# A change to a kernel

A Trainium2 kernel in Tile for eight cores. Each change is traced through the code before it is run; then its result is given, and at the end why.

## The inputs

From the reference program:

~~~python
kernel_name = 'mk_rec_standalone_d1_rec_cafcfc'
_drawn_inputs = setup_float32
def setup_float32(seed: int = 0):
    np.random.seed(seed)
    _w = jnp.asarray
    def _rec_inputs():
        import jax
        import jax.numpy as jnp
        _rk = jax.random.key(0)
        r_cin_inputs = 7.22013e-05 + 1.00017 * jax.random.normal(jax.random.fold_in(_rk, 1), (1024, 32, 64), jnp.float32)
        return r_cin_inputs
    r_cin_inputs = _rec_inputs()
    def _L0_rec_setup():
        import jax, jax.numpy as jnp
        import numpy as np
        FIELD = 32
        DIM = 64
        LAYER_SIZE = (128, 128)
        def _cin(x, weights, biases):
            B, F, D = x.shape
            hidden = x
            finals = []
            n_layers = len(weights)
            for i, (w, b) in enumerate(zip(weights, biases)):
                size = w.shape[0]
                z = jnp.einsum('bhd,bfd->bhfd', hidden, x).reshape(B, hidden.shape[1] * F, D)
                y = jnp.einsum('bcd,oc->bod', z, w) + b[None, :, None]
                y = jax.nn.relu(y)
                if i != n_layers - 1:
                    hidden, direct = (y[:, :size // 2, :], y[:, size // 2:, :])
                else:
                    direct = y
                finals.append(direct)
            return jnp.concatenate(finals, axis=1).sum(-1)
        key = jax.random.key(0)
        ks = jax.random.split(key, 5)
        B = 4096
        x = jax.random.normal(ks[0], (B, FIELD, DIM), dtype=jnp.float32)
        field_nums = [FIELD]
        params = {}
        for i, size in enumerate(LAYER_SIZE):
            in_ch = field_nums[-1] * field_nums[0]
            fan = 1.0 / np.sqrt(in_ch)
            params[f'w{i}'] = jax.random.uniform(ks[1 + 2 * i % 4], (size, in_ch), minval=-fan, maxval=fan, dtype=jnp.float32)
            params[f'b{i}'] = jax.random.uniform(ks[2 + 2 * i % 4], (size,), minval=-fan, maxval=fan, dtype=jnp.float32)
            field_nums.append(size // 2)
        return {'cin_inputs': x, 'w0': params['w0'], 'b0': params['b0'], 'w1': params['w1'], 'b1': params['b1']}
    _L0_rec_all = _L0_rec_setup()
    _L0_rec_in = {k: v for k, v in _L0_rec_all.items() if k in ('w0', 'b0', 'w1', 'b1', )}
    del _L0_rec_all
    return {
        "r_cin_inputs": r_cin_inputs,
        "L0_rec_w0": _L0_rec_in["w0"],
        "L0_rec_b0": _L0_rec_in["b0"],
        "L0_rec_w1": _L0_rec_in["w1"],
        "L0_rec_b1": _L0_rec_in["b1"],
    }
def setup_float32(seed=0):
    import zlib
    import numpy as np
    out = dict(_drawn_inputs(seed))
    spreads = {}
    factors = {}
    for name, (base, spread) in spreads.items():
        noise = np.random.default_rng([zlib.crc32(name.encode()), seed]).standard_normal(out[name].shape)
        drawn = base * np.exp(spread * noise) if base else spread * noise
        out[name] = jnp.asarray(drawn.astype(out[name].dtype))
    for name, factor in factors.items():
        out[name] = (out[name] * factor).astype(out[name].dtype)
    return out
def setup_inputs():
    return {k: jnp.asarray(v).astype(jnp.bfloat16) for k, v in setup_float32(0).items()}
~~~

## The kernel

This version passes the check below.

~~~python
import concourse.bass as bass
import concourse.tile as tile
from concourse import mybir
from concourse.masks import make_identity
ACT = mybir.ActivationFunctionType
ALU = mybir.AluOpType
ENG = mybir.EngineType
BF = mybir.dt.bfloat16
F32 = mybir.dt.float32
F = 32
D = 64
BLK = 512
HALF = 64
NR = [4, 4, 8, 16, 16, 8, 4, 4]
R0 = [sum(NR[:u]) for u in range(len(NR))]
NE = 56
def input_shard_spec():
    return {"r_cin_inputs": (("core_a", "core_b", "hbm"), None, None)}
def view(t, offset, dims):
    return bass.AP(t.tensor, t.offset + offset, dims)
def pitch(t):
    return t.ap[0][0]
def pieces(u):
    n = max(1, NR[u] // 8)
    return n, NR[u] * D // n
def kernel(tc, ins, outs):
    nc = tc.nc
    x = ins["r_cin_inputs"]
    w0, b0 = ins["L0_rec_w0"], ins["L0_rec_b0"]
    w1, b1 = ins["L0_rec_w1"], ins["L0_rec_b1"]
    out = outs[0]
    with (
        nc.allow_low_precision(reason="the sum over d stays fp32 in the engine; its one store is the bf16 output"),
        tc.sbuf_pool(name="const", bufs=1) as cst,
        tc.sbuf_pool(name="xa", bufs=2) as xa,
        tc.sbuf_pool(name="z", bufs=2) as zp,
        tc.sbuf_pool(name="h", bufs=2) as hp,
        tc.psum_pool(name="ps1", bufs=2) as ps1,
        tc.psum_pool(name="ps2", bufs=2) as ps2,
        tc.psum_pool(name="pst", bufs=2) as pst,
        tc.tile_pool(name="dram", bufs=1, space=bass.MemoryType.DRAM) as dram,
        tc.manual_schedule(engines={ENG.SP, ENG.PE, ENG.Activation, ENG.DVE, ENG.Pool}),
    ):
        scratch, loads, squares, prods, hiddens, hid, direct = {}, {}, {}, {}, {}, {}, {}
        def spread(u, engines):
            n = NR[u]
            xd = dram.tile([48, 2, n * D], BF, name="xd%d" % u)
            eng = iter(engines)
            for f0, fn in ((0, 32), (32, 16)):
                for h in range(2):
                    r0 = HALF * h + R0[u]
                    next(eng).dma_start(
                        out=xd[f0:f0 + fn, h, :].rearrange("f (b d) -> f b d", d=D),
                        in_=x[r0:r0 + n, 0:fn, :].rearrange("b f d -> f b d"))
            scratch[u] = xd
        def load(u, engines):
            W = NR[u] * D
            xd = scratch[u][:].rearrange("f h n -> f (h n)")
            row = pitch(xd)
            A = xa.tile([128, 2, W], BF, name="A%d" % u, tag="A", bufs=3)
            B = xa.tile([128, 4, 2, W], BF, name="B%d" % u, tag="B", bufs=3)
            eng = iter(engines)
            next(eng).dma_start(out=A[:].rearrange("p h n -> p (h n)"),
                                in_=view(xd, 0, [[row, F], [0, 4], [1, 2 * W]]))
            for k in range(4):
                next(eng).dma_start(out=B[:, k].rearrange("p h n -> p (h n)"),
                                    in_=view(xd, (4 * k + 1) * row, [[row, F], [row, 4], [1, 2 * W]]))
            n, w = pieces(u)
            XQ = xa.tile([128, BLK], BF, name="XQ")
            SQ = xa.tile([128, BLK], BF, name="SQ")
            next(eng).dma_start(out=XQ[0:64 * n, 0:w],
                                in_=view(xd, 0, [[w, 2 * n], [row, F], [1, w]]))
            loads[u] = A, B
            squares[u] = XQ, SQ
        def square(u):
            XQ, SQ = squares[u]
            n, w = pieces(u)
            nc.scalar.activation(SQ[0:64 * n, 0:w], XQ[0:64 * n, 0:w], ACT.Square)
        def products1(u, fine=False):
            A, B = loads[u]
            n, w = pieces(u)
            prods[u] = []
            for i in range(n):
                z = zp.tile([128, 4, 2, w], BF, name="z1", tag="z1", bufs=3)
                cols = slice(w * i, w * i + w)
                for k0, kn in ([(k, 1) for k in range(4)] if fine else [(0, 4)]):
                    nc.vector.tensor_tensor(
                        out=z[:, k0:k0 + kn],
                        in0=A[:, :, cols].unsqueeze(1).to_broadcast([128, kn, 2, w]),
                        in1=B[:, k0:k0 + kn, :, cols], op=ALU.mult)
                prods[u].append(z)
        def matmuls1(u):
            SQ = squares[u][1]
            n, w = pieces(u)
            psH = [ps1.tile([128, BLK], F32, name="psH") for i in range(n)]
            psD = [ps1.tile([128, BLK], F32, name="psD") for i in range(n)]
            for i in range(n):
                for k in range(4):
                    for half, pp in ((0, psH[i]), (1, psD[i])):
                        for h in range(2):
                            nc.tensor.matmul(
                                pp[64 * h:64 * h + 64, 0:w],
                                lhsT=w0T[:, k, 64 * half:64 * half + 64],
                                rhs=prods[u][i][:, k, h, :], start=(k == 0), stop=False,
                                tile_position=(0, 64 * h))
            for half, ps in ((0, psH), (1, psD)):
                for q in range(2 * n):
                    h, i = divmod(q, n)
                    nc.tensor.matmul(
                        ps[i][64 * h:64 * h + 64, 0:w],
                        lhsT=w0T[32 * q:32 * q + 32, 4, 64 * half:64 * half + 64],
                        rhs=SQ[32 * q:32 * q + 32, 0:w], start=False, stop=True,
                        tile_position=(32 * q, 64 * h))
            direct[u] = psD
            hiddens[u] = psH
        def relu1(u, i):
            n, w = pieces(u)
            Hs = hp.tile([128, w], BF, name="Hs", tag="Hs", bufs=3)
            nc.scalar.activation(Hs[:], hiddens[u][i][:, 0:w], ACT.Relu, bias=b0h[:])
            hid[u, i] = Hs
        def replicate(u, i, engines):
            n, w = pieces(u)
            hv = hid[u, i][:]
            ph = pitch(hv)
            H = hp.tile([128, 2, 4, w], BF, name="H", tag="H", bufs=4)
            eng = iter(engines)
            for h in range(2):
                for t, row, f0, fn in ((0, 0, 0, 32), (1, 32, 0, 32), (2, 16, 0, 32),
                                       (3, 48, 0, 16), (3, 0, 16, 16)):
                    next(eng).dma_start(
                        out=H[4 * f0:4 * (f0 + fn), h, t, :],
                        in_=view(hv, (64 * h + row) * ph, [[ph, fn], [0, 4], [1, w]]))
            hid[u, i] = H
        def sums(acc, rows, bias, r, col):
            junk = hp.tile([128, BLK], BF, name="junk", bufs=1)
            for j in range(rows):
                nc.scalar.activation(
                    junk[:, D * j:D * j + D], acc[:, D * j:D * j + D], ACT.Relu, bias=bias[:],
                    accum_out=r[:, col + j:col + j + 1])
        def column(u, i):
            n, w = pieces(u)
            c = R0[u] + (w // D) * i
            return (1, c - NE) if c >= NE else (0, c)
        def sums1(u, i):
            n, w = pieces(u)
            late, col = column(u, i)
            sums(direct[u][i], w // D, b0d, res1[late], col)
        def layer2(u, i, h, fine=False):
            A, B = loads[u]
            n, w = pieces(u)
            acc = ps2.tile([128, BLK], F32, name="acc")
            for t in (0, 2):
                z = zp.tile([128, 2, 4, w], BF, name="z2", tag="z2", bufs=5)
                for t0, tn in ((0, 1), (1, 1)) if fine else ((0, 2),):
                    nc.vector.tensor_tensor(
                        out=z[:, t0:t0 + tn],
                        in0=hid[u, i][:, h, t + t0:t + t0 + tn, :].unsqueeze(2).to_broadcast([128, tn, 4, w]),
                        in1=B[:, :, h, w * i:w * i + w].unsqueeze(1).to_broadcast([128, tn, 4, w]), op=ALU.mult)
                for tt in range(2):
                    for k in range(4):
                        c = 4 * (t + tt) + k
                        nc.tensor.matmul(acc[:, 0:w], lhsT=w1T[:, c, :], rhs=z[:, tt, k, :],
                                         start=(c == 0), stop=(c == 15))
            late, col = column(u, i)
            return lambda: sums(acc, w // D, b1t, res2[late][:, h], col)
        def transposed(r1, r2, rows, name):
            pt = pst.tile([rows, 3, 128], BF, name="pt")
            nc.tensor.transpose(pt[:, 0, :], r1[:], ident[:])
            for h in range(2):
                nc.tensor.transpose(pt[:, 1 + h, :], r2[:, h, :], ident[:])
            return pt
        def gather(pt, rows, r0, name, copy):
            mine = cst.tile([rows, 2, 192], BF, name="mine" + name)
            copy(mine[:, :, 0:64], pt[:, 0, :].rearrange("p (h o) -> p h o", h=2))
            copy(mine[:, :, 64:192], pt[:, 1:3, :])
            every = cst.tile([rows, 8, 2, 192], BF, name="every" + name)
            with tc.collective(replica_groups=[list(range(8))], shared_outs=[every[:]], sems=1) as cc:
                (recv,) = cc.sems
                cc.remote_dma_broadcast_einops(
                    every[:].rearrange("p r h o -> p r (h o)"), mine[:].rearrange("p h o -> p (h o)"),
                    remote_sem=recv, repeat="R p f -> S p R f")
                cc.wait_inc(recv, 16, acquire=[every[:]])
            nc.sync.dma_start(
                out=out.rearrange("(rh b) o -> b rh o", b=HALF)[r0:r0 + rows],
                in_=every[:].rearrange("p r h o -> p (r h) o"))
        def act_copy(o, i):
            nc.scalar.activation(o, i, ACT.Copy)
        S, P, C = nc.sync, nc.gpsimd, nc.scalar
        spread(0, (S, C, P, S))
        w0s = cst.tile([128, F, F], BF, name="w0s")
        C.dma_start(out=w0s[:].rearrange("o h f -> o (h f)"), in_=w0[:, :])
        w1s = cst.tile([128, 2 * F, F], BF, name="w1s")
        P.dma_start(out=w1s[:].rearrange("o h f -> o (h f)"), in_=w1[:, :])
        spread(1, (S, S, S, S))
        warm = cst.tile([128, 1], F32, name="warm")
        nc.vector.memset(warm[:], 0.0)
        act_copy(warm[:], warm[:])
        ident = cst.tile([128, 128], BF, name="ident")
        make_identity(nc, ident[:])
        load(0, (C, S, C, S, C, S))
        b0h = cst.tile([128, 1], BF, name="b0h")
        b0d = cst.tile([128, 1], BF, name="b0d")
        b1t = cst.tile([128, 1], BF, name="b1t")
        P.dma_start(out=b0h[0:64, :], in_=b0[0:64].unsqueeze(1))
        P.dma_start(out=b0h[64:128, :], in_=b0[0:64].unsqueeze(1))
        P.dma_start(out=b0d[0:64, :], in_=b0[64:128].unsqueeze(1))
        P.dma_start(out=b0d[64:128, :], in_=b0[64:128].unsqueeze(1))
        P.dma_start(out=b1t[:, :], in_=b1[:].unsqueeze(1))
        spread(2, (P,) * 4)
        load(1, (S,) * 6)
        w0e = zp.tile([128, F, 48], BF, name="w0e", tag="z2", bufs=5)
        w0f = w0s[:].rearrange("o h f -> o f h")
        nc.vector.tensor_add(out=w0e[:, :, 0:32], in0=w0s[:], in1=w0f)
        nc.vector.tensor_add(out=w0e[:, :, 32:48], in0=w0s[:, :, 0:16], in1=w0f[:, :, 0:16])
        we, p0 = w0e[:], pitch(w0e[:])
        twice = view(we, 16, [[p0, 128], [49, F]])
        nc.vector.tensor_scalar_mul(twice, twice, 0.5)
        w0g = cst.tile([128, 5, 128], BF, name="w0g")
        nc.vector.tensor_copy(w0g[:, 0:4].rearrange("o k (f q) -> o k f q", q=4),
                              view(we, 1, [[p0, 128], [4, 4], [49, F], [1, 4]]))
        nc.vector.tensor_copy(w0g[:, 4].rearrange("o (q f) -> o q f", q=4),
                              view(w0s[:], 0, [[pitch(w0s[:]), 128], [0, 4], [F + 1, F]]))
        w0T = cst.tile([128, 5, 128], BF, name="w0T")
        pt0 = pst.tile([128, 8, 128], BF, name="pt")
        for k in range(5):
            nc.tensor.transpose(pt0[:, k, :], w0g[:, k], ident[:])
        act_copy(w0T[:], pt0[:, 0:5, :])
        square(0)
        products1(0, fine=True)
        w1e = zp.tile([128, 2 * F, 48], BF, name="w1e", tag="z2", bufs=5)
        nc.vector.tensor_copy(w1e[:, :, 0:32], w1s[:])
        nc.vector.tensor_copy(w1e[:, :, 32:48], w1s[:, :, 0:16])
        p1 = pitch(w1e[:])
        w1g = zp.tile([128, 16, 128], BF, name="w1g", tag="z2", bufs=5)
        w1T = cst.tile([128, 16, 128], BF, name="w1T")
        for t, row, f0, fn in ((0, 0, 0, 32), (1, 32, 0, 32), (2, 16, 0, 32), (3, 48, 0, 16), (3, 0, 16, 16)):
            nc.vector.tensor_copy(
                w1g[:, 4 * t:4 * t + 4].rearrange("o k (f q) -> o k f q", q=4)[:, :, f0:f0 + fn],
                view(w1e[:], 48 * row + f0 + 1, [[p1, 128], [4, 4], [49, fn], [1, 4]]))
        res1 = [cst.tile([128, NE], BF, name="res1e"), cst.tile([128, HALF - NE], BF, name="res1l")]
        res2 = [cst.tile([128, 2, NE], BF, name="res2e"), cst.tile([128, 2, HALF - NE], BF, name="res2l")]
        matmuls1(0)
        relu1(0, 0)
        replicate(0, 0, (S, C, S, C, S, C, S, C, S, C))
        for t in range(2):
            pt = pst.tile([128, 8, 128], BF, name="pt")
            for k in range(8):
                nc.tensor.transpose(pt[:, k, :], w1g[:, 8 * t + k], ident[:])
            act_copy(w1T[:, 8 * t:8 * t + 8, :], pt[:])
        products1(1)
        square(1)
        matmuls1(1)
        relu1(1, 0)
        load(2, (S,) * 6)
        replicate(1, 0, (P,) * 10)
        spread(3, (P,) * 4)
        sums1(0, 0)
        products1(2)
        square(2)
        matmuls1(2)
        relu1(2, 0)
        load(3, (S,) * 6)
        replicate(2, 0, (S,) * 10)
        spread(4, (P,) * 4)
        sums1(1, 0)
        s = layer2(0, 0, 0, True); s()
        s = layer2(0, 0, 1); s()
        sums1(2, 0)
        s = layer2(1, 0, 0); s()
        s = layer2(1, 0, 1); s()
        square(3)
        s = layer2(2, 0, 0)
        products1(3)
        s()
        matmuls1(3)
        relu1(3, 0)
        relu1(3, 1)
        replicate(3, 0, (S, S, P, P, P, S, S, P, P, P))
        replicate(3, 1, (S, S, P, P, P, S, S, P, P, P))
        load(4, (S,) * 6)
        spread(5, (P,) * 4)
        s = layer2(2, 0, 1); s()
        sums1(3, 0)
        s = layer2(3, 0, 0); s()
        sums1(3, 1)
        s = layer2(3, 0, 1); s()
        square(4)
        s = layer2(3, 1, 0)
        products1(4)
        s()
        matmuls1(4)
        relu1(4, 0)
        relu1(4, 1)
        replicate(4, 0, (S, S, P, P, P, S, S, P, P, P))
        replicate(4, 1, (S, S, P, P, P, S, S, P, P, P))
        load(5, (S,) * 6)
        spread(6, (P,) * 4)
        spread(7, (P,) * 4)
        s = layer2(3, 1, 1); s()
        sums1(4, 0)
        s = layer2(4, 0, 0); s()
        sums1(4, 1)
        square(5)
        s = layer2(4, 0, 1)
        products1(5)
        s()
        matmuls1(5)
        relu1(5, 0)
        replicate(5, 0, (S, S, P, P, P, S, S, P, P, P))
        load(6, (S,) * 6)
        load(7, (S,) * 6)
        s = layer2(4, 1, 0); s()
        sums1(5, 0)
        square(6)
        s = layer2(4, 1, 1)
        products1(6)
        s()
        matmuls1(6)
        relu1(6, 0)
        replicate(6, 0, (S, S, P, P, P, S, S, P, P, P))
        square(7)
        s = layer2(5, 0, 0)
        products1(7)
        s()
        matmuls1(7)
        relu1(7, 0)
        replicate(7, 0, (S, S, P, P, P, S, S, P, P, P))
        s = layer2(5, 0, 1); s()
        sums1(6, 0)
        sums1(7, 0)
        s = layer2(6, 0, 0)
        pt = transposed(res1[0], res2[0], NE, "e")
        gather(pt, NE, 0, "e", act_copy)
        s()
        s = layer2(6, 0, 1); s()
        s = layer2(7, 0, 0); s()
        s = layer2(7, 0, 1); s()
        pt = transposed(res1[1], res2[1], HALF - NE, "l")
        gather(pt, HALF - NE, NE, "l", nc.vector.tensor_copy)
~~~

## The check

Each version is built for the chip and then run in the instruction-level simulator with its race detector on. The run must end, and the outputs must be finite and agree with the reference within bounds. A version can fail by a data race, a semaphore race, a deadlock, NaN or inf, wrong values, a read of memory that it has not written, or a refusal by the build. The simulator fills memory that was never written with NaN and refuses most reads of bytes that still belong to an earlier tile. Tile gives a tile its slot at its first write; tiles of one tag take their slots in the order in which the code first writes them, while other ready work may be reordered; a deadlock over slots is found when the kernel is built. The race detector takes semaphore waits and drains, with what follows from them, as order. Queue order serves between TensorE's matmuls and transposes, except in the row-tile case below; on another engine it does not order a compute instruction's write after an earlier compute instruction's read, whatever the distance. It also counts as data races, when nothing orders them, two engines on one PSUM bank and 32-partition quadrant, reads included; two matmuls from different row tiles of one tiling mode into one bank and quadrant; and two Pool instructions in which different Q7 cores both read or both write the same 16 partitions, the cores being counted from each operand's start partition. A wait on an engine's compute instruction covers its earlier compute instructions. Most reads of SBUF or PSUM bytes last written under another tensor's name are refused, padding included.

## Change 1, to the kernel above

~~~diff
--- before.py
+++ after.py
@@ -11,9 +11,9 @@
 D = 64
 BLK = 512
 HALF = 64
-NR = [4, 4, 8, 16, 16, 8, 4, 4]
+NR = [4, 8, 8, 16, 16, 8, 4]
 R0 = [sum(NR[:u]) for u in range(len(NR))]
-NE = 56
+NE = 52
 def input_shard_spec():
     return {"r_cin_inputs": (("core_a", "core_b", "hbm"), None, None)}
 def view(t, offset, dims):
@@ -115,21 +115,22 @@
             hiddens[u] = psH
         def relu1(u, i):
             n, w = pieces(u)
-            Hs = hp.tile([128, w], BF, name="Hs", tag="Hs", bufs=3)
-            nc.scalar.activation(Hs[:], hiddens[u][i][:, 0:w], ACT.Relu, bias=b0h[:])
+            Hs = hp.tile([64, 2, w], BF, name="Hs", tag="Hs", bufs=3)
+            for h in range(2):
+                p = slice(64 * h, 64 * h + 64)
+                nc.scalar.activation(Hs[:, h], hiddens[u][i][p, 0:w], ACT.Relu, bias=b0h[p])
             hid[u, i] = Hs
         def replicate(u, i, engines):
             n, w = pieces(u)
-            hv = hid[u, i][:]
+            hv = hid[u, i][:].rearrange("p h n -> p (h n)")
             ph = pitch(hv)
-            H = hp.tile([128, 2, 4, w], BF, name="H", tag="H", bufs=4)
+            H = hp.tile([128, 4, 2, w], BF, name="H", tag="H", bufs=4)
             eng = iter(engines)
-            for h in range(2):
-                for t, row, f0, fn in ((0, 0, 0, 32), (1, 32, 0, 32), (2, 16, 0, 32),
-                                       (3, 48, 0, 16), (3, 0, 16, 16)):
-                    next(eng).dma_start(
-                        out=H[4 * f0:4 * (f0 + fn), h, t, :],
-                        in_=view(hv, (64 * h + row) * ph, [[ph, fn], [0, 4], [1, w]]))
+            for t, row, f0, fn in ((0, 0, 0, 32), (1, 32, 0, 32), (2, 16, 0, 32),
+                                   (3, 48, 0, 16), (3, 0, 16, 16)):
+                next(eng).dma_start(
+                    out=H[4 * f0:4 * (f0 + fn), t].rearrange("p h n -> p (h n)"),
+                    in_=view(hv, row * ph, [[ph, fn], [0, 4], [1, 2 * w]]))
             hid[u, i] = H
         def sums(acc, rows, bias, r, col):
             junk = hp.tile([128, BLK], BF, name="junk", bufs=1)
@@ -154,7 +155,7 @@
                 for t0, tn in ((0, 1), (1, 1)) if fine else ((0, 2),):
                     nc.vector.tensor_tensor(
                         out=z[:, t0:t0 + tn],
-                        in0=hid[u, i][:, h, t + t0:t + t0 + tn, :].unsqueeze(2).to_broadcast([128, tn, 4, w]),
+                        in0=hid[u, i][:, t + t0:t + t0 + tn, h, :].unsqueeze(2).to_broadcast([128, tn, 4, w]),
                         in1=B[:, :, h, w * i:w * i + w].unsqueeze(1).to_broadcast([128, tn, 4, w]), op=ALU.mult)
                 for tt in range(2):
                     for k in range(4):
@@ -186,18 +187,19 @@
         def act_copy(o, i):
             nc.scalar.activation(o, i, ACT.Copy)
         S, P, C = nc.sync, nc.gpsimd, nc.scalar
-        spread(0, (S, C, P, S))
+        spread(0, (S, C, P, P))
         w0s = cst.tile([128, F, F], BF, name="w0s")
-        C.dma_start(out=w0s[:].rearrange("o h f -> o (h f)"), in_=w0[:, :])
+        S.dma_start(out=w0s[:].rearrange("o h f -> o (h f)"), in_=w0[:, :])
         w1s = cst.tile([128, 2 * F, F], BF, name="w1s")
         P.dma_start(out=w1s[:].rearrange("o h f -> o (h f)"), in_=w1[:, :])
-        spread(1, (S, S, S, S))
+        ident = cst.tile([128, 128], BF, name="ident")
+        make_identity(nc, ident[:])
+        spread(1, (P, P, P, P))
         warm = cst.tile([128, 1], F32, name="warm")
         nc.vector.memset(warm[:], 0.0)
         act_copy(warm[:], warm[:])
-        ident = cst.tile([128, 128], BF, name="ident")
-        make_identity(nc, ident[:])
-        load(0, (C, S, C, S, C, S))
+        load(0, (S, S, S, P, P, S))
+        load(1, (S,) * 6)
         b0h = cst.tile([128, 1], BF, name="b0h")
         b0d = cst.tile([128, 1], BF, name="b0d")
         b1t = cst.tile([128, 1], BF, name="b1t")
@@ -207,7 +209,6 @@
         P.dma_start(out=b0d[64:128, :], in_=b0[64:128].unsqueeze(1))
         P.dma_start(out=b1t[:, :], in_=b1[:].unsqueeze(1))
         spread(2, (P,) * 4)
-        load(1, (S,) * 6)
         w0e = zp.tile([128, F, 48], BF, name="w0e", tag="z2", bufs=5)
         w0f = w0s[:].rearrange("o h f -> o f h")
         nc.vector.tensor_add(out=w0e[:, :, 0:32], in0=w0s[:], in1=w0f)
@@ -239,101 +240,70 @@
                 view(w1e[:], 48 * row + f0 + 1, [[p1, 128], [4, 4], [49, fn], [1, 4]]))
         res1 = [cst.tile([128, NE], BF, name="res1e"), cst.tile([128, HALF - NE], BF, name="res1l")]
         res2 = [cst.tile([128, 2, NE], BF, name="res2e"), cst.tile([128, 2, HALF - NE], BF, name="res2l")]
+        def block(u, i, h, *between, fine=False):
+            finish = layer2(u, i, h, fine)
+            for f, *args in between:
+                f(*args)
+            finish()
+        def layer1(u, *replicas):
+            matmuls1(u)
+            for i, engines in enumerate(replicas):
+                relu1(u, i)
+                replicate(u, i, engines)
         matmuls1(0)
         relu1(0, 0)
-        replicate(0, 0, (S, C, S, C, S, C, S, C, S, C))
+        replicate(0, 0, (S, P, S, P, S))
         for t in range(2):
             pt = pst.tile([128, 8, 128], BF, name="pt")
             for k in range(8):
                 nc.tensor.transpose(pt[:, k, :], w1g[:, 8 * t + k], ident[:])
             act_copy(w1T[:, 8 * t:8 * t + 8, :], pt[:])
+        square(1)
         products1(1)
-        square(1)
-        matmuls1(1)
-        relu1(1, 0)
         load(2, (S,) * 6)
-        replicate(1, 0, (P,) * 10)
-        spread(3, (P,) * 4)
+        layer1(1, (P,) * 5)
+        spread(3, (S,) * 4)
+        load(3, (S,) * 6)
         sums1(0, 0)
-        products1(2)
-        square(2)
-        matmuls1(2)
-        relu1(2, 0)
-        load(3, (S,) * 6)
-        replicate(2, 0, (S,) * 10)
-        spread(4, (P,) * 4)
+        block(0, 0, 0, fine=True)
+        block(0, 0, 1, (square, 2), (products1, 2))
+        layer1(2, (P,) * 5)
+        spread(4, (S,) * 4)
+        load(4, (S,) * 6)
         sums1(1, 0)
-        s = layer2(0, 0, 0, True); s()
-        s = layer2(0, 0, 1); s()
+        block(1, 0, 0)
         sums1(2, 0)
-        s = layer2(1, 0, 0); s()
-        s = layer2(1, 0, 1); s()
-        square(3)
-        s = layer2(2, 0, 0)
-        products1(3)
-        s()
-        matmuls1(3)
-        relu1(3, 0)
-        relu1(3, 1)
-        replicate(3, 0, (S, S, P, P, P, S, S, P, P, P))
-        replicate(3, 1, (S, S, P, P, P, S, S, P, P, P))
-        load(4, (S,) * 6)
-        spread(5, (P,) * 4)
-        s = layer2(2, 0, 1); s()
+        block(1, 0, 1, (square, 3), (products1, 3))
+        layer1(3, (P,) * 5, (P,) * 5)
+        spread(5, (S,) * 4)
+        load(5, (S,) * 6)
+        spread(6, (S,) * 4)
+        load(6, (S,) * 6)
+        block(2, 0, 0)
         sums1(3, 0)
-        s = layer2(3, 0, 0); s()
+        block(2, 0, 1)
         sums1(3, 1)
-        s = layer2(3, 0, 1); s()
-        square(4)
-        s = layer2(3, 1, 0)
-        products1(4)
-        s()
-        matmuls1(4)
-        relu1(4, 0)
-        relu1(4, 1)
-        replicate(4, 0, (S, S, P, P, P, S, S, P, P, P))
-        replicate(4, 1, (S, S, P, P, P, S, S, P, P, P))
-        load(5, (S,) * 6)
-        spread(6, (P,) * 4)
-        spread(7, (P,) * 4)
-        s = layer2(3, 1, 1); s()
+        block(3, 0, 0, (square, 4), (products1, 4))
+        layer1(4, (P,) * 5, (P,) * 5)
+        block(3, 0, 1)
         sums1(4, 0)
-        s = layer2(4, 0, 0); s()
+        block(3, 1, 0)
         sums1(4, 1)
-        square(5)
-        s = layer2(4, 0, 1)
-        products1(5)
-        s()
-        matmuls1(5)
-        relu1(5, 0)
-        replicate(5, 0, (S, S, P, P, P, S, S, P, P, P))
-        load(6, (S,) * 6)
-        load(7, (S,) * 6)
-        s = layer2(4, 1, 0); s()
+        block(3, 1, 1)
+        block(4, 0, 0, (square, 5), (products1, 5))
+        layer1(5, (P,) * 5)
+        block(4, 0, 1)
         sums1(5, 0)
-        square(6)
-        s = layer2(4, 1, 1)
-        products1(6)
-        s()
-        matmuls1(6)
-        relu1(6, 0)
-        replicate(6, 0, (S, S, P, P, P, S, S, P, P, P))
-        square(7)
-        s = layer2(5, 0, 0)
-        products1(7)
-        s()
-        matmuls1(7)
-        relu1(7, 0)
-        replicate(7, 0, (S, S, P, P, P, S, S, P, P, P))
-        s = layer2(5, 0, 1); s()
+        block(4, 1, 0, (square, 6), (products1, 6))
+        layer1(6, (P,) * 5)
+        block(4, 1, 1)
         sums1(6, 0)
-        sums1(7, 0)
-        s = layer2(6, 0, 0)
+        block(5, 0, 0)
+        finish = layer2(5, 0, 1)
         pt = transposed(res1[0], res2[0], NE, "e")
         gather(pt, NE, 0, "e", act_copy)
-        s()
-        s = layer2(6, 0, 1); s()
-        s = layer2(7, 0, 0); s()
-        s = layer2(7, 0, 1); s()
+        finish()
+        block(6, 0, 0)
+        block(6, 0, 1)
         pt = transposed(res1[1], res2[1], HALF - NE, "l")
         gather(pt, HALF - NE, NE, "l", nc.vector.tensor_copy)
~~~

### Trace

1. The diff in order.
 - `NR` becomes `[4, 8, 8, 16, 16, 8, 4]` and `NE` becomes 52. This alters shapes or offsets in `pieces`, `R0`, `column`, `res1`, `res2` and `gather`.
 - `relu1` writes `Hs` as `[64, 2, w]` with two activations. The second reads PSUM partitions 64 to 127.
 - `replicate` makes `H` `[128, 4, 2, w]` with five DMAs in place of ten, and `layer2` indexes it to match.
 - The prologue moves `w0s`, `spread(1)`, `make_identity` and `load(1)` between queues.
 - The main sequence uses `block` and `layer1`. All replicas except unit 0's go to P; later spreads and loads go to S, and the loads are issued earlier.
 - The early gather has 52 rows and the late one 12.

2. Do the units cover the rows? `NR` sums to 64, and `R0` = 0, 4, 12, 20, 36, 52, 60. Unit 4's pieces land at columns 36 and 44, so 44..51 is the last early range. Unit 5 gives `c` = 52, late column 0, eight columns; unit 6 gives 60, late column 8, four. That makes 12 = 64 - 52. `sums1` is called for 0, 1, 2, (3,0), (3,1), (4,0), (4,1), 5 and 6. `layer2` runs for both halves of each piece: through `block`, and once through `finish`. Every column of `res1` and `res2` is written.

3. The new activation. For h=1 it reads `hiddens[u][i][64:128, 0:w]` with bias `b0h[64:128]` and writes `Hs[:, 1]` on partitions 0 to 63. Input and bias share start partition 64. The output starts at another quadrant, which is a separate operand with its own start. ScalarE may read PSUM and write SBUF, and the bf16 output is in SBUF. The matmuls put half h on `pp[64 * h:64 * h + 64]`, and `b0h` holds `b0[0:64]` in both halves, so the values are right. Could the h=0 read meet the PE still finishing h=1 in that bank? Those are quadrants 0-1 against 2-3, and the Trainium skill's PSUM page states that different quadrants do not collide.

4. The replica. `hv` is `[64, 2w]`, and `ph` is its row pitch. Rows taken are 0..31, 32..63, 16..47, 48..63 and 0..15, so none passes 63. The source is `[[ph, fn], [0, 4], [1, 2w]]`, and the destination is 4·fn partitions by 2w contiguous elements. For w=512 both hold 128·1024 elements when fn=32. In each DMA, partition 4·(f0 + f) + q gets hidden row `row` + f, as before. For t=3 the two parts cover partitions 0..63 and 64..127. `layer2` reads `hid[:, t + t0:t + t0 + tn, h, :]`, giving `[128, tn, w]`, then `unsqueeze(2)`; this matches the new order t, h. Each replica tuple has five engines, each `load` six, each `spread` four.

5. B slots (three). `load(3)` waits on S for B0, whose last reader is `block(0, 0, 1)`. Is anything that block needs behind it on S? `load(0)`, `load(2)` and replica 0's S parts come earlier; replicas 1 and 2 are on P. `load(4)` needs B1, released by `block(1, 0, 1)`, whose trailing `products1(3)` needs only `load(3)`. `load(5)` needs B2, released by `block(2, 0, 1)`. `load(6)` needs B3, released by `block(3, 1, 1)`; `products1(6)` comes later, in `block(4, 1, 0)`. A slots follow `products1`, which is earlier still.

6. XQ and SQ (two each). `load(6)` is issued before `square(4)` in code order, and XQ6 needs XQ4 free. Does that close a cycle? `square(4)` is on ACT and needs `load(4)`, which is ahead on S. After `load(6)` S carries only the gather stores, so S merely waits. SQ(u) needs `matmuls1(u-2)`, always earlier.

7. H (four) and Hs (three). The H order is 0, 1, 2, 3a, 3b, 4a, 4b, 5, 6. 3b needs H0 freed by `block(0, 0, 1)`, which is earlier. 4a needs H1 and 4b needs H2, both done before `block(3, 0, 0)`. 5 needs 3a, freed by `block(3, 0, 1)`, before `layer1(5)`. 6 needs 3b, freed by `block(3, 1, 1)`, before `layer1(6)`. Hs frees once its replica lands. The P queue holds nothing that waits backwards.

8. PSUM slots. `matmuls1(2)` takes unit 0's psD, freed by `sums1(0, 0)`. `matmuls1(3)` takes two, freed by `sums1(1, 0)` and `sums1(2, 0)`, both ahead. `matmuls1(4)` follows both unit 3 sums, and units 5 and 6 follow `sums1(4, 0)` and `sums1(4, 1)`. psH frees at `relu1`. `acc` has two slots, and each `finish` precedes the third request. Inside a block, `square` sits on ACT ahead of `finish` and needs only a load and an older matmul, so no circle forms. z1 asks for three slots at most: units 3a and 3b take those of 0 and 1, already consumed. z2 pairs free through PE in order, after `w0e`, `w1e` and `w1g`.

9. The prologue. `ident` is built on Pool before its first transpose, and `w0s` on S before the DVE adds; tracked dependencies supply the waits. `load(1)` on S waits for `spread(1)` on P, which lies ahead of P's pieces of `load(0)`; these need only `spread(0)`. `xd` rows reach 4·3+1+31+3 = 47 of 48, all written. Unit 1 with 8 rows has n=1, w=512, the form unit 2 already takes.

10. Space. Hs grows from 1 to 2 KiB per slot, 3 KiB in all. A, B, z1, z2 and H come to 12+48+24+40+32 = 156 KiB, Hs to 6, XQ and SQ to 4, junk to 1, and the constants to about 28: 195 KiB against about 208.

11. Gathers. `transposed` writes `[52, 3, 128]` and later `[12, 3, 128]`, with even unit-step runs. Early columns are all written before `transposed(res1[0], ...)`, since `block(4, 1, 1)` precedes it; late columns follow unit 6. ACT copies "e" after PE's transposes, which need older ACT sums only. `wait_inc(recv, 16)` is unchanged; a DMA's full count is 16 whatever k, by the Trainium skill's DMA page, so 13 or 12 engines serve. The output slices are 0:52 and 52:64. Whether the broadcast helper limits row counts is not printed.

12. Weighing. No fault was met. The riskiest new access is the activation from PSUM partitions 64..127 into `Hs` partitions 0..63, closed by bias and input sharing partition 64 and by the source rows ending at 63. Next is the earlier issue of `load(6)`, closed by S holding nothing that `square(4)` needs. The forecast is a pass, with a small residue for the 52 and 12 row broadcasts.

Verdict before the run: it passes the check (chance of passing: 82 in 100).

### Result

The version passed the check.

## Why change 1 passed

A near version deadlocked:

~~~text
concourse.bass_interp.DeadlockException: Deadlock detected!
Tile psD_504 (needed by I-523, InstMatmult from kernel.py::101) is waiting for a slot of tag 'psD' (without tag= or offset=, a tile's tag is its name) of pool 'ps1' (bufs=2); all of that tag's slots are held by psD_382, psD_503.
Tile B6_584 (needed by I-586, InstDMACopy from kernel.py::66) is waiting for a slot of tag 'B' of pool 'xa' (bufs=3); all of that tag's slots are held by B3_310, B4_418, B5_569.
If the tiles on a line above must be live at the same time, raise bufs= for their tag or give some of them another tag.
[cut]
~~~

From that version to this one:

~~~diff
--- before.py
+++ after.py
@@ -273,4 +273,5 @@
         sums1(1, 0)
         block(1, 0, 0)
+        sums1(2, 0)
         block(1, 0, 1, (square, 3), (products1, 3))
         layer1(3, (P,) * 5, (P,) * 5)
@@ -279,5 +280,4 @@
         spread(6, (S,) * 4)
         load(6, (S,) * 6)
-        sums1(2, 0)
         block(2, 0, 0)
         sums1(3, 0)
~~~

The place that could most easily break is the `psD` slots of pool `ps1` (bufs=2). `matmuls1(3)` runs with two pieces, so it needs both slots: unit 1's, freed by `sums1(1, 0)`, and unit 2's, freed by `sums1(2, 0)`. Both calls stand before `layer1(3, (P,) * 5, (P,) * 5)`, and each needs only an older matmul, so ACT can run them first.

The near version put `sums1(2, 0)` after `load(6, (S,) * 6)`, hence behind `relu1(3, 0)` and `relu1(3, 1)` on ACT. Those wait for `matmuls1(3)`, and ACT keeps the order written, since `tc.manual_schedule` lists `ENG.Activation`. PE stops at the second piece's first `psD` write, which precedes the loop that finishes `psH[0]`. That closes a circle.

The message fits: `psD_504` waits while `psD_382` and `psD_503` hold the slots. These are unit 3's second piece, unit 2's tile and unit 3's first: 382 falls between `B3_310` and `B4_418`, as `layer1(2)` falls between `load(3)` and `load(4)`, and 503 and 504 fall between `B4_418` and `B5_569`, as `layer1(3)` does between `load(4)` and `load(5)`. The `B6_584` line is downstream: B3, B4 and B5 cannot be freed while unit 3 is stuck. The rule, that a tile waits until its tag has a free slot, comes from the message. The old kernel was protected likewise: there `sums1(2, 0)` stands well before `matmuls1(3)`.

The trace in hindsight. Step 8 decided it: `matmuls1(3)` takes two slots, "freed by `sums1(1, 0)` and `sums1(2, 0)`, both ahead". Step 12 did not rank this among the riskiest places, yet it is where the near version broke.

Step 1 is wrong in a detail: `load(1)` is on S before and after, and it and `make_identity` only move to an earlier place in the code. Step 11 is false in its reason: "a DMA's full count is 16 whatever k" does not explain `wait_inc(recv, 16)`. With `repeat=` each sender adds 2 to a receiver's semaphore, and 8 senders give 16; the count does not depend on the 52 or 12 rows.

Step 11's open doubt, whether the broadcast accepts 52 and 12 rows, is settled by the pass in the simulator. A run on a chip is not run.

To carry over. When a kernel's calls are reordered under a two-slot PSUM tag, check for each unit that takes both slots that the ACT reads freeing them are queued before the ACT instructions that wait on that unit's own matmuls.
